# Zero-filling the unwritten rows of the expert dispatch buffer, with a new row layout per expert

A Trainium2 kernel in Tile, reviewed for correctness before it was run.

## The reference

~~~python
import numpy as np
import jax
import jax.numpy as jnp
def _softmax(x, axis=-1):
    return jax.nn.softmax(x, axis=axis)
def _gelu(x):
    return jax.nn.gelu(x, approximate=True)
def _silu(x):
    return jax.nn.silu(x)
def _sigmoid(x):
    return jax.nn.sigmoid(x)
def _layernorm(x, axis=-1, eps=1e-05):
    m = jnp.mean(x, axis=axis, keepdims=True)
    v = jnp.var(x, axis=axis, keepdims=True)
    return (x - m) / jnp.sqrt(v + eps)
def _scatter_add(tgt, idx, src, axis=0):
    return tgt.at[idx].add(src)
def _segment_sum(src, seg, n):
    return jax.ops.segment_sum(src, seg, n)
kernel_name = 'mk_seq_preln_d1_jaxref_r4_f75eec'
def setup_inputs(seed: int=0):
    np.random.seed(seed)
    _w = jnp.asarray
    def _L0_attn_setup():
        import jax, jax.numpy as jnp
        import numpy as np
        D_IN = 256
        D_OUT = 256
        key = jax.random.key(seed)
        kx, kq, kk, kv = jax.random.split(key, 4)
        x = jax.random.normal(kx, (4, 512, D_IN), dtype=jnp.float32)
        s = 1.0 / np.sqrt(D_IN)
        Wq = jax.random.uniform(kq, (D_IN, D_OUT), jnp.float32, -s, s)
        Wk = jax.random.uniform(kk, (D_IN, D_OUT), jnp.float32, -s, s)
        Wv = jax.random.uniform(kv, (D_IN, D_OUT), jnp.float32, -s, s)
        return {'x': x, 'Wq': Wq, 'Wk': Wk, 'Wv': Wv}
    _L0_attn_in = _L0_attn_setup()
    def _L0_ffn_setup():
        import jax, jax.numpy as jnp
        import numpy as np
        B, S, H = (2, 512, 256)
        E_ROUTED = 8
        TOP_K = 2
        I = 512
        key = jax.random.key(seed)
        ks = jax.random.split(key, 9)
        s = 0.02
        return {'x': jax.random.normal(ks[0], (B, S, H), dtype=jnp.float32), 'shared_gate': jax.random.normal(ks[1], (I, H), dtype=jnp.float32) * s, 'shared_up': jax.random.normal(ks[2], (I, H), dtype=jnp.float32) * s, 'shared_down': jax.random.normal(ks[3], (H, I), dtype=jnp.float32) * s, 'gate_w': jax.random.normal(ks[4], (E_ROUTED, H, I), dtype=jnp.float32) * s, 'up_w': jax.random.normal(ks[5], (E_ROUTED, H, I), dtype=jnp.float32) * s, 'down_w': jax.random.normal(ks[6], (E_ROUTED, I, H), dtype=jnp.float32) * s, 'router_w': jax.random.normal(ks[7], (E_ROUTED, H), dtype=jnp.float32) * s, 'routing_bias': jnp.zeros((E_ROUTED,), dtype=jnp.float32)}
    _L0_ffn_in = _L0_ffn_setup()
    _d = {'L0_attn_x': _L0_attn_in['x'], 'L0_attn_Wq': _L0_attn_in['Wq'], 'L0_attn_Wk': _L0_attn_in['Wk'], 'L0_attn_Wv': _L0_attn_in['Wv'], 'L0_ffn_shared_gate': _L0_ffn_in['shared_gate'], 'L0_ffn_shared_up': _L0_ffn_in['shared_up'], 'L0_ffn_shared_down': _L0_ffn_in['shared_down'], 'L0_ffn_gate_w': _L0_ffn_in['gate_w'], 'L0_ffn_up_w': _L0_ffn_in['up_w'], 'L0_ffn_down_w': _L0_ffn_in['down_w'], 'L0_ffn_router_w': _L0_ffn_in['router_w'], 'L0_ffn_routing_bias': _L0_ffn_in['routing_bias']}
    _x0 = _d['L0_attn_x']
    _d['L0_attn_x'] = jax.random.normal(jax.random.fold_in(jax.random.key(seed), 1), (8, 512, 256), dtype=_x0.dtype)
    del _x0
    return _d
def reference(L0_attn_x, L0_attn_Wq, L0_attn_Wk, L0_attn_Wv, L0_ffn_shared_gate, L0_ffn_shared_up, L0_ffn_shared_down, L0_ffn_gate_w, L0_ffn_up_w, L0_ffn_down_w, L0_ffn_router_w, L0_ffn_routing_bias):
    def _L0_attn_ref(x, Wq, Wk, Wv):
        import jax, jax.numpy as jnp
        import numpy as np
        D_IN = 256
        D_OUT = 256
        n = x.shape[1]
        q = jnp.einsum('bnd,de->bne', x, Wq)
        k = jnp.einsum('bnd,de->bne', x, Wk)
        v = jnp.einsum('bnd,de->bne', x, Wv)
        scores = jnp.einsum('bqe,bke->bqk', q, k)
        causal = jnp.tril(jnp.ones((n, n), dtype=bool))
        scores = jnp.where(causal, scores, -jnp.inf)
        attn = jax.nn.softmax(scores / jnp.sqrt(jnp.float32(k.shape[-1])), axis=-1)
        return jnp.einsum('bqk,bke->bqe', attn, v)
    def _L0_ffn_ref(x, shared_gate, shared_up, shared_down, gate_w, up_w, down_w, router_w, routing_bias):
        import jax, jax.numpy as jnp
        import numpy as np
        B, S, H = (2, 512, 256)
        E_ROUTED = 8
        TOP_K = 2
        I = 512
        b, s, h = x.shape
        shared = jnp.einsum('bsi,hi->bsh', jax.nn.silu(jnp.einsum('bsh,ih->bsi', x, shared_gate)) * jnp.einsum('bsh,ih->bsi', x, shared_up), shared_down)
        logits = jnp.einsum('bsh,eh->bse', x, router_w) + routing_bias
        probs = jax.nn.sigmoid(logits)
        scores, indices = jax.lax.top_k(probs, TOP_K)
        scores = scores / jnp.sum(scores, axis=-1, keepdims=True)
        t = b * s
        xf = x.reshape(t, h)
        idx = indices.reshape(t, TOP_K)
        sc = scores.reshape(t, TOP_K)
        w = jnp.zeros((t, E_ROUTED), dtype=x.dtype)
        w = w.at[jnp.arange(t)[:, None], idx].add(sc)
        g = jax.nn.silu(jnp.einsum('th,ehi->tei', xf, gate_w))
        u = jnp.einsum('th,ehi->tei', xf, up_w)
        combined = jnp.einsum('tei,eih,te->th', g * u, down_w, w)
        return shared + combined.reshape(b, s, h)
    x = L0_attn_x
    x = x + _L0_attn_ref(_layernorm(x, axis=-1), L0_attn_Wq, L0_attn_Wk, L0_attn_Wv)
    x = x + _L0_ffn_ref(_layernorm(x, axis=-1), L0_ffn_shared_gate, L0_ffn_shared_up, L0_ffn_shared_down, L0_ffn_gate_w, L0_ffn_up_w, L0_ffn_down_w, L0_ffn_router_w, L0_ffn_routing_bias)
    return x
_drawn_inputs = setup_inputs
def setup_inputs(seed=0):
    import zlib
    import numpy as np
    out = dict(_drawn_inputs(seed))
    spreads = {'L0_ffn_routing_bias': (0.0, 0.8)}
    factors = {'L0_ffn_gate_w': 3.398,
     'L0_ffn_up_w': 3.355,
     'L0_ffn_down_w': 3.355,
     'L0_ffn_router_w': 3.923,
     'L0_ffn_shared_gate': 2.858,
     'L0_ffn_shared_up': 2.692,
     'L0_ffn_shared_down': 2.703}
    for name, (base, spread) in spreads.items():
        noise = np.random.default_rng([zlib.crc32(name.encode()), seed]).standard_normal(out[name].shape)
        drawn = base * np.exp(spread * noise) if base else spread * noise
        out[name] = jnp.asarray(drawn.astype(out[name].dtype))
    for name, factor in factors.items():
        out[name] = (out[name] * factor).astype(out[name].dtype)
    return out
~~~

## The kernel before

This version produced NaN or inf:

~~~text
NonfiniteError: rows_h_75 has 17152 nan elements, 52.34375%
~~~

~~~python
from contextlib import ExitStack
import concourse.bass as bass
import concourse.tile as tile
from concourse import mybir
from concourse.bass import ds, ts
from concourse.masks import make_causal_mask, make_identity, make_upper_triangular
from concourse._compat import with_exitstack
F32 = mybir.dt.float32
I32 = mybir.dt.int32
AF = mybir.ActivationFunctionType
ALU = mybir.AluOpType
AX = mybir.AxisListType
PSUM = bass.MemoryType.PSUM
DRAM = bass.MemoryType.DRAM
P = 128
EPS = 1e-5
MASKED = -1e30
IN_TABLE = "the table's entries are worked out below from counts of tokens, and lie within these bounds for any counts"
@with_exitstack
def kernel_body(
    ctx: ExitStack,
    tc: tile.TileContext,
    x: bass.AP,
    wq: bass.AP,
    wk: bass.AP,
    wv: bass.AP,
    sh_gate: bass.AP,
    sh_up: bass.AP,
    sh_down: bass.AP,
    gate_w: bass.AP,
    up_w: bass.AP,
    down_w: bass.AP,
    router: bass.AP,
    r_bias: bass.AP,
    out: bass.AP,
):
    nc = tc.nc
    B, S, D = x.shape
    E, _, I = gate_w.shape
    TOP = 2
    NT = S // P
    ND = D // P
    NI = I // P
    NALL = B * NT
    T = B * S
    NS = (TOP * T + E * (P - 1)) // P
    ROWS = E * T + NS * P
    WE = 2 * ND * I + NI * D
    EARLY = B // 2
    RS = 1.0 / D ** 0.5
    assert D == 256, "the scale of the scores is a power of two, so it goes into q exactly"
    const = ctx.enter_context(tc.tile_pool(name="const", bufs=1))
    keep = ctx.enter_context(tc.tile_pool(name="keep", bufs=1))
    small = ctx.enter_context(tc.tile_pool(name="small", bufs=4))
    dram = ctx.enter_context(tc.tile_pool(name="dram", bufs=1, space=DRAM))
    ps_t = ctx.enter_context(tc.tile_pool(name="ps_t", bufs=2, space=PSUM))
    ps_m = ctx.enter_context(tc.tile_pool(name="ps_m", bufs=4, space=PSUM))
    ps_o = ctx.enter_context(tc.tile_pool(name="ps_o", bufs=2, space=PSUM))
    rows_h = dram.tile([ROWS, D], F32, tag="rows_h", name="rows_h")
    rows_y = dram.tile([NS * P, D], F32, tag="rows_y", name="rows_y")
    x2_d = [dram.tile([P, NT, D], F32, tag=f"x2d{b}", name=f"x2d{b}") for b in range(B)]
    sh_d = [dram.tile([P, NT, D], F32, tag=f"shd{b}", name=f"shd{b}") for b in range(EARLY)]
    hT_d = {b: dram.tile([P, ND, S], F32, tag=f"hTd{b}", name=f"hTd{b}") for b in range(EARLY, B)}
    w_qkv = []
    for n, w in (("q", wq), ("k", wk), ("v", wv)):
        t = const.tile([P, ND, D], F32, tag=f"w{n}", name=f"w{n}")
        nc.scalar.dma_start(out=t, in_=w.rearrange("(c p) e -> p c e", p=P))
        w_qkv.append(t)
    wq_sb, wk_sb, wv_sb = w_qkv
    r_sb = const.tile([P, ND, E], F32, tag="router", name="r_sb")
    nc.scalar.dma_start(out=r_sb, in_=router.rearrange("(c p) e -> p c e", p=P))
    bias_sb = const.tile([P, NT, E], F32, tag="bias", name="bias_sb")
    for c in range(NT):
        nc.scalar.dma_start(out=bias_sb[:, c, :], in_=r_bias.to_broadcast([P, E]))
    ident = const.tile([P, P], F32, tag="ident", name="ident")
    make_identity(nc, ident)
    causal = const.tile([P, P], F32, tag="causal", name="causal")
    make_causal_mask(nc, causal, MASKED)
    minus_half = const.tile([P, NT], F32, tag="mhalf", name="minus_half")
    nc.gpsimd.memset(minus_half, -0.5)
    before = const.tile([P, P], F32, tag="before", name="before")
    make_upper_triangular(nc, before, 1.0, diag=False)
    ones = const.tile([P, P], F32, tag="ones", name="ones")
    nc.gpsimd.memset(ones, 1.0)
    order = const.tile([P, NT, E], F32, tag="order", name="order")
    base = const.tile([P, NT, E], F32, tag="base", name="base")
    for e in range(E):
        nc.gpsimd.memset(order[:, :, e : e + 1], float(E - e))
        nc.gpsimd.memset(base[:, :, e : e + 1], float(e * T))
    steps = const.tile([P, E, NALL], F32, tag="steps", name="steps")
    nc.gpsimd.iota(steps, pattern=[[0, E], [P, NALL]], base=0, channel_multiplier=0,
                   allow_small_or_imprecise_dtypes=True)
    slot_no = const.tile([P, NS, E], F32, tag="slot_no", name="slot_no")
    nc.gpsimd.iota(slot_no, pattern=[[1, NS], [0, E]], base=0, channel_multiplier=0,
                   allow_small_or_imprecise_dtypes=True)
    w_all = keep.tile([P, E * WE], F32, tag="w_all", name="w_all")
    w_sh = keep.tile([P, WE], F32, tag="w_sh", name="w_sh")
    def load_expert(dst, g, u, d):
        gu = ND * I
        nc.sync.dma_start(out=dst[:, :gu].rearrange("p (c i) -> p c i", c=ND), in_=g.rearrange("(c p) i -> p c i", p=P))
        nc.sync.dma_start(out=dst[:, gu : 2 * gu].rearrange("p (c i) -> p c i", c=ND), in_=u.rearrange("(c p) i -> p c i", p=P))
        nc.sync.dma_start(out=dst[:, 2 * gu :].rearrange("p (c h) -> p c h", c=NI), in_=d.rearrange("(c p) h -> p c h", p=P))
    run = keep.tile([P, NT + 1, E], F32, tag="run", name="run")
    nc.gpsimd.memset(run, 0.0)
    hots = [keep.tile([P, NALL, E], F32, tag=f"hot{r}", name=f"hot{r}") for r in range(TOP)]
    tops = [keep.tile([P, NALL], F32, tag=f"top{r}", name=f"top{r}") for r in range(TOP)]
    slots = [keep.tile([P, NALL], F32, tag=f"slot{r}", name=f"slot{r}") for r in range(TOP)]
    def stats_of(mv, src, c):
        st = small.tile([P, 6], F32, tag="bnst", name="bnst")
        nc.vector.bn_stats(out=st, in_=src)
        nc.vector.bn_aggr(out=mv[:, c, :], in_=st)
    def rstd_of(mv):
        var = small.tile([P, NT], F32, tag="var", name="var")
        nc.vector.tensor_scalar_add(var, mv[:, :, 1], EPS)
        rstd = small.tile([P, NT], F32, tag="rstd", name="rstd")
        nc.gpsimd.tensor_tensor(out=rstd, in0=var, in1=minus_half, op=ALU.pow)
        return rstd
    with ExitStack() as first:
        work = first.enter_context(tc.tile_pool(name="work", bufs=2))
        def load_x(b):
            t = work.tile([P, NT, D], F32, tag="x", name=f"x{b}", bufs=2)
            src = x[b].rearrange("(c p) d -> p c d", p=P)
            for c in range(NT):
                nc.sync.dma_start(out=t[:, c, :], in_=src[:, c, :])
            return t
        def normalized_T(mv, xb, dst, tag, bufs):
            rstd = rstd_of(mv)
            rows = []
            for c in range(NT):
                xn = work.tile([P, D], F32, tag=tag, name=tag, bufs=bufs)
                nc.vector.tensor_scalar(
                    out=xn, in0=xb[:, c, :],
                    scalar1=mv[:, c, 0:1], scalar2=rstd[:, c : c + 1],
                    op0=ALU.subtract, op1=ALU.mult,
                )
                rows.append(xn)
            for k in range(ND):
                pt = ps_t.tile([P, S], F32, tag="t", name="pt")
                for c in range(NT):
                    nc.tensor.transpose(pt[:, ts(c, P)], rows[c][:, ts(k, P)], ident)
                nc.scalar.copy(dst[:, k, :], pt)
            return rows
        def project(xb):
            mv = small.tile([P, NT, 2], F32, tag="mv", name="mv")
            for c in range(NT):
                stats_of(mv, xb[:, c, :], c)
            xT = work.tile([P, ND, S], F32, tag="xT", name="xT", bufs=1)
            normalized_T(mv, xb, xT, "xn", 4)
            qT = work.tile([P, ND, S], F32, tag="qT", name="qT")
            kT = work.tile([P, ND, S], F32, tag="kT", name="kT")
            v = work.tile([P, NT, D], F32, tag="v", name="v")
            for w, dst in ((wq_sb, qT), (wk_sb, kT)):
                for m in range(ND):
                    pm = ps_m.tile([P, S], F32, tag="m", name="pm")
                    for k in range(ND):
                        nc.tensor.matmul(
                            pm, lhsT=w[:, k, ts(m, P)], rhs=xT[:, k, :],
                            start=(k == 0), stop=(k == ND - 1),
                        )
                    if dst is qT:
                        nc.scalar.activation(dst[:, m, :], pm, AF.Copy, scale=RS)
                    else:
                        nc.vector.tensor_copy(dst[:, m, :], pm)
            for c in range(NT):
                pm = ps_m.tile([P, D], F32, tag="m", name="pm")
                for k in range(ND):
                    nc.tensor.matmul(
                        pm, lhsT=xT[:, k, ts(c, P)], rhs=wv_sb[:, k, :],
                        start=(k == 0), stop=(k == ND - 1),
                    )
                nc.vector.tensor_copy(v[:, c, :], pm)
            return qT, kT, v
        def scores(i, qT, kT):
            n = (i + 1) * P
            sc = ps_m.tile([P, S], F32, tag="m", name="sc")
            for k in range(ND):
                nc.tensor.matmul(
                    sc[:, :n], lhsT=qT[:, k, ts(i, P)], rhs=kT[:, k, :n],
                    start=(k == 0), stop=(k == ND - 1),
                )
            nc.vector.tensor_tensor(out=sc[:, ts(i, P)], in0=sc[:, ts(i, P)], in1=causal, op=ALU.add)
            top = small.tile([P, 1], F32, tag="top", name="top")
            nc.vector.tensor_reduce(out=top, in_=sc[:, :n], axis=AX.X, op=ALU.max, negate=True)
            ex = work.tile([P, S], F32, tag="ex", name="ex")
            tot = small.tile([P, 1], F32, tag="tot", name="tot")
            nc.scalar.activation(ex[:, :n], sc[:, :n], AF.Exp, bias=top, accum_out=tot)
            inv = small.tile([P, 1], F32, tag="inv", name="inv")
            nc.vector.reciprocal(inv, tot)
            return ex, inv
        def attend(xb, i, ex, inv, v, mv):
            n = (i + 1) * P
            pt = ps_t.tile([P, S], F32, tag="t", name="pt")
            for j in range(i + 1):
                nc.tensor.transpose(pt[:, ts(j, P)], ex[:, ts(j, P)], ident)
            exT = work.tile([P, S], F32, tag="exT", name="exT")
            nc.scalar.copy(exT[:, :n], pt[:, :n])
            av = ps_o.tile([P, D], F32, tag="o", name="av")
            for j in range(i + 1):
                nc.tensor.matmul(
                    av, lhsT=exT[:, ts(j, P)], rhs=v[:, j, :], start=(j == 0), stop=(j == i)
                )
            nc.vector.scalar_tensor_tensor(
                out=xb[:, i, :], in0=av, scalar=inv, in1=xb[:, i, :], op0=ALU.mult, op1=ALU.add
            )
            stats_of(mv, xb[:, i, :], i)
        def route(b, hT):
            pl = ps_o.tile([P, NT, E], F32, tag="o", name="pl")
            for c in range(NT):
                for k in range(ND):
                    nc.tensor.matmul(
                        pl[:, c, :], lhsT=hT[:, k, ts(c, P)], rhs=r_sb[:, k, :],
                        start=(k == 0), stop=(k == ND - 1),
                    )
            wide = [P, NT, E]
            prob = small.tile(wide, F32, tag="prob", name="prob")
            nc.vector.tensor_tensor(out=prob, in0=pl, in1=bias_sb, op=ALU.add)
            nc.scalar.activation(prob, prob, AF.Exp, scale=-1.0)
            nc.vector.tensor_scalar_add(prob, prob, 1.0)
            nc.vector.reciprocal(prob, prob)
            here = ts(b, NT)
            for r in range(TOP):
                top, hot = tops[r][:, here], hots[r][:, here, :]
                nc.vector.tensor_reduce(out=top, in_=prob, axis=AX.X, op=ALU.max)
                nc.vector.tensor_tensor(
                    out=hot, in0=prob, in1=top.unsqueeze(2).to_broadcast(wide), op=ALU.is_equal
                )
                nc.vector.tensor_tensor(out=hot, in0=hot, in1=order, op=ALU.mult)
                win = small.tile([P, NT], F32, tag="win", name="win")
                nc.vector.tensor_reduce(out=win, in_=hot, axis=AX.X, op=ALU.max)
                nc.vector.tensor_tensor(
                    out=hot, in0=order, in1=win.unsqueeze(2).to_broadcast(wide), op=ALU.is_equal
                )
                if r == 0:
                    nc.vector.scalar_tensor_tensor(
                        out=prob, in0=hot, scalar=-2.0, in1=prob, op0=ALU.mult, op1=ALU.add
                    )
            mask = small.tile(wide, F32, tag="mask", name="mask")
            nc.vector.tensor_tensor(out=mask, in0=hots[0][:, here, :], in1=hots[1][:, here, :], op=ALU.add)
            if b:
                nc.vector.tensor_copy(run[:, 0, :], run[:, NT, :])
            for c in range(NT):
                nc.vector.tensor_tensor(out=run[:, c + 1, :], in0=run[:, c, :], in1=mask[:, c, :], op=ALU.add)
            pp = ps_o.tile(wide, F32, tag="o", name="pp")
            nc.tensor.matmul(pp, lhsT=before, rhs=mask, start=True, stop=False)
            nc.tensor.matmul(pp, lhsT=ones, rhs=run[:, :NT, :], start=False, stop=True)
            place = small.tile(wide, F32, tag="place", name="place")
            nc.vector.tensor_tensor(out=place, in0=pp, in1=base, op=ALU.add)
            at = small.tile([P, TOP, NT], I32, tag="at", name="at")
            for r in range(TOP):
                pick = small.tile(wide, F32, tag="pick", name="pick")
                nc.vector.tensor_tensor(out=pick, in0=place, in1=hots[r][:, here, :], op=ALU.mult)
                nc.vector.tensor_reduce(out=slots[r][:, here], in_=pick, axis=AX.X, op=ALU.add)
                nc.vector.tensor_copy(at[:, r, :], slots[r][:, here])
            return at
        def dispatch(at, rows):
            for c in range(NT):
                for r in range(TOP):
                    nc.gpsimd.indirect_dma_start(
                        out=rows_h[:, :], out_offset=bass.IndirectOffsetOnAxis(ap=at[:, r, c : c + 1], axis=0),
                        in_=rows[c], in_offset=None,
                    )
        def shared_beside(b, half, hT):
            n = S // 2
            at = ds(half * n, n)
            gu = ND * I
            hid = work.tile([P, NI, n], F32, tag="hid", name="hid", bufs=1)
            for m in range(NI):
                pg = ps_m.tile([P, 2, n], F32, tag="m", name="pg")
                for w in range(2):
                    for k in range(ND):
                        nc.tensor.matmul(
                            pg[:, w, :], lhsT=w_sh[:, ds(w * gu + k * I + m * P, P)], rhs=hT[:, k, at],
                            start=(k == 0), stop=(k == ND - 1),
                        )
                sg = work.tile([P, n], F32, tag="sg", name="sg")
                nc.scalar.activation(sg, pg[:, 0, :], AF.Tanh, scale=0.5)
                nc.vector.scalar_tensor_tensor(
                    out=sg, in0=sg, scalar=1.0, in1=pg[:, 0, :], op0=ALU.add, op1=ALU.mult
                )
                nc.vector.tensor_tensor(out=hid[:, m, :], in0=pg[:, 1, :], in1=sg, op=ALU.mult)
            for j in range(n // P):
                po = ps_o.tile([P, D], F32, tag="o", name="po")
                for m in range(NI):
                    nc.tensor.matmul(
                        po, lhsT=hid[:, m, ts(j, P)], rhs=w_sh[:, ds(2 * gu + m * D, D)],
                        start=(m == 0), stop=(m == NI - 1),
                    )
                sh = work.tile([P, D], F32, tag="sh", name="sh")
                nc.scalar.activation(sh, po, AF.Copy, scale=0.5)
                nc.sync.dma_start(out=sh_d[b][:, half * (n // P) + j, :], in_=sh)
        xb = load_x(0)
        made = project(xb)
        load_expert(w_sh, sh_gate, sh_up, sh_down)
        waiting = []
        for b in range(B):
            qT, kT, v = made
            nxt = load_x(b + 1) if b + 1 < B else None
            if b < E:
                load_expert(w_all[:, ts(b, WE)], gate_w[b], up_w[b], down_w[b])
            mv = small.tile([P, NT, 2], F32, tag="mv2", name="mv2")
            sc = scores(0, qT, kT)
            for i in range(NT):
                ahead = scores(i + 1, qT, kT) if i + 1 < NT else None
                if ahead is None and nxt is not None:
                    made = project(nxt)
                attend(xb, i, *sc, v, mv)
                sc = ahead
            nc.sync.dma_start(out=x2_d[b], in_=xb)
            hT = work.tile([P, ND, S], F32, tag="hT", name="hT", bufs=3)
            rows = normalized_T(mv, xb, hT, "hn", 8)
            dispatch(route(b, hT), rows)
            if b < EARLY:
                waiting += [(b, 0, hT), (b, 1, hT)]
            else:
                nc.sync.dma_start(out=hT_d[b], in_=hT)
            if waiting:
                shared_beside(*waiting.pop(0))
        while waiting:
            shared_beside(*waiting.pop(0))
    pc = ps_o.tile([P, E], F32, tag="o", name="pc")
    nc.tensor.matmul(pc, lhsT=ones, rhs=run[:, NT, :], start=True, stop=True)
    count = keep.tile([P, E], F32, tag="count", name="count")
    nc.vector.tensor_copy(count, pc)
    more = keep.tile([P, E, NALL], F32, tag="more", name="more")
    nc.vector.tensor_tensor(
        out=more, in0=count.unsqueeze(2).to_broadcast([P, E, NALL]), in1=steps, op=ALU.is_gt
    )
    tiles = keep.tile([P, E], F32, tag="tiles", name="tiles")
    nc.vector.tensor_reduce(out=tiles, in_=more, axis=AX.X, op=ALU.add)
    ends = keep.tile([P, E], F32, tag="ends", name="ends")
    nc.vector.tensor_tensor_scan(ends, ones[:, :E], tiles, 0.0, ALU.mult, ALU.add)
    by_tile = [P, NS, E]
    past = keep.tile(by_tile, F32, tag="past", name="past")
    nc.vector.tensor_tensor(out=past, in0=ends.unsqueeze(1).to_broadcast(by_tile), in1=slot_no, op=ALU.is_le)
    whose = keep.tile([P, NS], F32, tag="whose", name="whose")
    nc.vector.tensor_reduce(out=whose, in_=past, axis=AX.X, op=ALU.add)
    nc.vector.tensor_tensor(out=past, in0=past, in1=tiles.unsqueeze(1).to_broadcast(by_tile), op=ALU.mult)
    start = keep.tile([P, NS], F32, tag="start", name="start")
    nc.vector.tensor_reduce(out=start, in_=past, axis=AX.X, op=ALU.add)
    nc.vector.tensor_tensor(out=start, in0=slot_no[:, :, 0], in1=start, op=ALU.subtract)
    nc.vector.tensor_scalar(out=start, in0=start, scalar1=float(P), scalar2=None, op0=ALU.mult)
    table = keep.tile([P, 2, NS], I32, tag="table", name="table")
    nc.vector.scalar_tensor_tensor(
        out=table[:, 0, :], in0=whose, scalar=float(T), in1=start, op0=ALU.mult, op1=ALU.add
    )
    nc.vector.tensor_scalar(
        out=table[:, 1, :], in0=whose, scalar1=float(E - 1), scalar2=float(WE), op0=ALU.min, op1=ALU.mult
    )
    wide = [P, NALL, E]
    shift = keep.tile([P, E], F32, tag="shift", name="shift")
    nc.vector.tensor_tensor(out=shift, in0=ends, in1=tiles, op=ALU.subtract)
    nc.vector.scalar_tensor_tensor(
        out=shift, in0=shift, scalar=float(P), in1=base[:, 0, :], op0=ALU.mult, op1=ALU.subtract
    )
    both = keep.tile([P, NALL], F32, tag="both", name="both")
    nc.vector.tensor_tensor(out=both, in0=tops[0], in1=tops[1], op=ALU.add)
    nc.vector.reciprocal(both, both)
    lies = []
    for r in range(TOP):
        moved = keep.tile(wide, F32, tag="moved", name="moved")
        nc.vector.tensor_tensor(out=moved, in0=hots[r], in1=shift.unsqueeze(1).to_broadcast(wide), op=ALU.mult)
        by = keep.tile([P, NALL], F32, tag="by", name="by")
        nc.vector.tensor_reduce(out=by, in_=moved, axis=AX.X, op=ALU.add)
        lie = keep.tile([P, NALL], I32, tag=f"lie{r}", name=f"lie{r}")
        nc.vector.tensor_tensor(out=lie, in0=slots[r], in1=by, op=ALU.add)
        nc.vector.tensor_tensor(out=tops[r], in0=tops[r], in1=both, op=ALU.mult)
        lies.append(lie)
    late = ctx.enter_context(tc.tile_pool(name="late", bufs=2))
    gu = ND * I
    def fetch(t):
        row = nc.sync.value_load(table[0:1, 0, t : t + 1])
        row = nc.s_assert_within(row, 0, ROWS - P, skip_runtime_bounds_check_because=IN_TABLE)
        h = late.tile([P, D], F32, tag="h", name="h", bufs=4)
        nc.sync.dma_start(out=h, in_=rows_h[ds(row, P), :])
        return h
    def expert_up(t, h):
        w = nc.tensor.value_load(table[0:1, 1, t : t + 1])
        w = nc.s_assert_within(w, 0, (E - 1) * WE, skip_runtime_bounds_check_because=IN_TABLE)
        pt = ps_t.tile([P, D], F32, tag="t", name="pt")
        for k in range(ND):
            nc.tensor.transpose(pt[:, ts(k, P)], h[:, ts(k, P)], ident)
        hT = late.tile([P, D], F32, tag="hTt", name="hTt")
        nc.scalar.copy(hT, pt)
        pg = ps_m.tile([P, I], F32, tag="m", name="pg")
        pu = ps_m.tile([P, I], F32, tag="m", name="pu")
        for dst, off in ((pg, 0), (pu, gu)):
            for k in range(ND):
                nc.tensor.matmul(
                    dst, lhsT=hT[:, ts(k, P)], rhs=w_all[:, ds(w + (off + k * I), I)],
                    start=(k == 0), stop=(k == ND - 1),
                )
        sg = late.tile([P, I], F32, tag="sgt", name="sgt")
        nc.scalar.activation(sg, pg, AF.Silu)
        hid = late.tile([P, I], F32, tag="hidt", name="hidt")
        nc.vector.tensor_tensor(out=hid, in0=pu, in1=sg, op=ALU.mult)
        return w, hid
    def expert_down(t, w, hid):
        pt = ps_t.tile([P, I], F32, tag="t", name="pt")
        for m in range(NI):
            nc.tensor.transpose(pt[:, ts(m, P)], hid[:, ts(m, P)], ident)
        hidT = late.tile([P, I], F32, tag="hidT", name="hidT")
        nc.vector.tensor_copy(hidT, pt)
        po = ps_o.tile([P, D], F32, tag="o", name="po")
        for m in range(NI):
            nc.tensor.matmul(
                po, lhsT=hidT[:, ts(m, P)], rhs=w_all[:, ds(w + (2 * gu + m * D), D)],
                start=(m == 0), stop=(m == NI - 1),
            )
        y = late.tile([P, D], F32, tag="y", name="y", bufs=3)
        nc.vector.tensor_copy(y, po)
        nc.sync.dma_start(out=rows_y[ts(t, P), :], in_=y)
    AHEAD = 3
    fetched = [fetch(t) for t in range(AHEAD)]
    pending = None
    for t in range(NS):
        if t + AHEAD < NS:
            fetched.append(fetch(t + AHEAD))
        up = expert_up(t, fetched[t])
        if pending is not None:
            expert_down(*pending)
        pending = (t, *up)
    expert_down(*pending)
    def hidden(b):
        hT = late.tile([P, ND, S], F32, tag="hTl", name="hTl")
        nc.sync.dma_start(out=hT, in_=hT_d[b])
        hid = late.tile([P, NI, S], F32, tag="hidl", name="hidl")
        for m in range(NI):
            pg = ps_m.tile([P, S], F32, tag="m", name="pg")
            pu = ps_m.tile([P, S], F32, tag="m", name="pu")
            for dst, off in ((pg, 0), (pu, gu)):
                for k in range(ND):
                    nc.tensor.matmul(
                        dst, lhsT=w_sh[:, ds(off + k * I + m * P, P)], rhs=hT[:, k, :],
                        start=(k == 0), stop=(k == ND - 1),
                    )
            sg = late.tile([P, S], F32, tag="sgl", name="sgl", bufs=3)
            nc.scalar.activation(sg, pg, AF.Silu)
            nc.vector.tensor_tensor(out=hid[:, m, :], in0=pu, in1=sg, op=ALU.mult)
        return hid
    def total(b, c, sh):
        n = b * NT + c
        x2 = late.tile([P, D], F32, tag="x2", name="x2", bufs=3)
        nc.sync.dma_start(out=x2, in_=x2_d[b][:, c, :])
        for r in range(TOP):
            g = late.tile([P, D], F32, tag=f"g{r}", name=f"g{r}", bufs=3)
            nc.gpsimd.indirect_dma_start(
                out=g, out_offset=None, in_=rows_y[:, :],
                in_offset=bass.IndirectOffsetOnAxis(ap=lies[r][:, n : n + 1], axis=0),
            )
            nc.vector.scalar_tensor_tensor(
                out=x2, in0=g, scalar=tops[r][:, n : n + 1], in1=x2, op0=ALU.mult, op1=ALU.add
            )
        nc.vector.tensor_tensor(out=x2, in0=sh, in1=x2, op=ALU.add)
        nc.sync.dma_start(out=out[b, ts(c, P), :], in_=x2)
    def early_total(b, c):
        sh = late.tile([P, D], F32, tag="shl", name="shl", bufs=3)
        nc.sync.dma_start(out=sh, in_=sh_d[b][:, c, :])
        total(b, c, sh)
    def down(b, hid):
        for c in range(NT):
            po = ps_o.tile([P, D], F32, tag="o", name="po")
            for m in range(NI):
                nc.tensor.matmul(
                    po, lhsT=hid[:, m, ts(c, P)], rhs=w_sh[:, ds(2 * gu + m * D, D)],
                    start=(m == 0), stop=(m == NI - 1),
                )
            total(b, c, po)
    for b in range(EARLY, B):
        hid = hidden(b)
        for c in range(NT):
            early_total(b - EARLY, c)
        down(b, hid)
def kernel(**inputs):
    import numpy as _np
    import concourse.bacc as _bacc
    import concourse.tile as _tile
    from concourse import mybir as _mybir
    from concourse.bass_utils import run_bass_kernel_spmd as _run
    given = {k: _np.asarray(v) for k, v in inputs.items()}
    laid = {
        "x": given["L0_attn_x"],
        "wq": given["L0_attn_Wq"],
        "wk": given["L0_attn_Wk"],
        "wv": given["L0_attn_Wv"],
        "sh_gate": given["L0_ffn_shared_gate"].T,
        "sh_up": given["L0_ffn_shared_up"].T,
        "sh_down": given["L0_ffn_shared_down"].T,
        "gate_w": given["L0_ffn_gate_w"],
        "up_w": given["L0_ffn_up_w"],
        "down_w": given["L0_ffn_down_w"],
        "router": given["L0_ffn_router_w"].T,
        "r_bias": given["L0_ffn_routing_bias"].reshape(1, -1),
    }
    nc = _bacc.Bacc("TRN2", target_bir_lowering=False, num_devices=1)
    arrays, args = {}, []
    for name, a in laid.items():
        a = _np.ascontiguousarray(a)
        arrays[f"in_{name}_dram"] = a
        args.append(nc.dram_tensor(f"in_{name}_dram", a.shape, _mybir.dt.from_np(a.dtype), kind="ExternalInput").ap())
    out = nc.dram_tensor("out_0_dram", given["L0_attn_x"].shape, F32, kind="ExternalOutput").ap()
    with _tile.TileContext(nc) as tc:
        kernel_body(tc, *args, out)
    r = _run(nc, [arrays], core_ids=[0])
    return r.results[0]["out_0_dram"]
~~~

## The change

The dispatch buffer `rows_h` was read in whole 128-row tiles, although an expert's last tile is only partly filled by scattered tokens and surplus slots read rows that no token reaches. The new layout gives each expert `OWN = T + P` rows and puts `SPARE` tiles behind the last expert for the surplus slots. The spare tiles are zeroed at the start. Once the token counts are known, 128 rows of zeros are written directly after each expert's last token, so every row that `fetch` reads holds either a token or zero.

~~~diff
--- before.py
+++ after.py
@@ -43,9 +43,11 @@
     NI = I // P
     NALL = B * NT
     T = B * S
     NS = (TOP * T + E * (P - 1)) // P
-    ROWS = E * T + NS * P
+    OWN = T + P
+    SPARE = NS - TOP * T // P
+    ROWS = E * OWN + SPARE * P
     WE = 2 * ND * I + NI * D
     EARLY = B // 2
     RS = 1.0 / D ** 0.5
     assert D == 256, "the scale of the scores is a power of two, so it goes into q exactly"
@@ -85,15 +87,19 @@
     order = const.tile([P, NT, E], F32, tag="order", name="order")
     base = const.tile([P, NT, E], F32, tag="base", name="base")
     for e in range(E):
         nc.gpsimd.memset(order[:, :, e : e + 1], float(E - e))
-        nc.gpsimd.memset(base[:, :, e : e + 1], float(e * T))
+        nc.gpsimd.memset(base[:, :, e : e + 1], float(e * OWN))
     steps = const.tile([P, E, NALL], F32, tag="steps", name="steps")
     nc.gpsimd.iota(steps, pattern=[[0, E], [P, NALL]], base=0, channel_multiplier=0,
                    allow_small_or_imprecise_dtypes=True)
     slot_no = const.tile([P, NS, E], F32, tag="slot_no", name="slot_no")
     nc.gpsimd.iota(slot_no, pattern=[[1, NS], [0, E]], base=0, channel_multiplier=0,
                    allow_small_or_imprecise_dtypes=True)
+    zeros = const.tile([P, D], F32, tag="zeros", name="zeros")
+    nc.gpsimd.memset(zeros, 0.0)
+    for s in range(SPARE):
+        nc.scalar.dma_start(out=rows_h[ds(E * OWN + s * P, P), :], in_=zeros)
     w_all = keep.tile([P, E * WE], F32, tag="w_all", name="w_all")
     w_sh = keep.tile([P, WE], F32, tag="w_sh", name="w_sh")
     def load_expert(dst, g, u, d):
         gu = ND * I
@@ -320,8 +326,14 @@
     pc = ps_o.tile([P, E], F32, tag="o", name="pc")
     nc.tensor.matmul(pc, lhsT=ones, rhs=run[:, NT, :], start=True, stop=True)
     count = keep.tile([P, E], F32, tag="count", name="count")
     nc.vector.tensor_copy(count, pc)
+    blank = keep.tile([P, E], I32, tag="blank", name="blank")
+    nc.vector.tensor_tensor(out=blank, in0=count, in1=base[:, 0, :], op=ALU.add)
+    for e in range(E):
+        row = nc.sync.value_load(blank[0:1, e : e + 1])
+        row = nc.s_assert_within(row, e * OWN, e * OWN + T, skip_runtime_bounds_check_because=IN_TABLE)
+        nc.sync.dma_start(out=rows_h[ds(row, P), :], in_=zeros)
     more = keep.tile([P, E, NALL], F32, tag="more", name="more")
     nc.vector.tensor_tensor(
         out=more, in0=count.unsqueeze(2).to_broadcast([P, E, NALL]), in1=steps, op=ALU.is_gt
     )
@@ -340,9 +352,9 @@
     nc.vector.tensor_tensor(out=start, in0=slot_no[:, :, 0], in1=start, op=ALU.subtract)
     nc.vector.tensor_scalar(out=start, in0=start, scalar1=float(P), scalar2=None, op0=ALU.mult)
     table = keep.tile([P, 2, NS], I32, tag="table", name="table")
     nc.vector.scalar_tensor_tensor(
-        out=table[:, 0, :], in0=whose, scalar=float(T), in1=start, op0=ALU.mult, op1=ALU.add
+        out=table[:, 0, :], in0=whose, scalar=float(OWN), in1=start, op0=ALU.mult, op1=ALU.add
     )
     nc.vector.tensor_scalar(
         out=table[:, 1, :], in0=whose, scalar1=float(E - 1), scalar2=float(WE), op0=ALU.min, op1=ALU.mult
     )
~~~

## The check

The check is the build for the chip, then a run in the instruction-level simulator with its race detector on. The run must end, and the outputs must be finite and agree with the reference within bounds. The ways it can end:

A. it passes
B. a data race: two accesses to the same memory (SBUF, PSUM or DRAM) that nothing orders, a PSUM bank conflict among them
C. a semaphore race: a wait that different increments can meet, or an increment or clear that is not ordered with a wait and can change what the wait sees
D. deadlock or hang: instructions wait on each other for ever, whether the build finds the cycle, the simulator stops, or the run times out
E. NaN or inf turns up in an output or on the way
F. wrong values: finite, but they differ from the reference by more than the check allows
G. a read of memory that was never written or still holds another tile's data, or an access out of bounds
H. the build refuses the kernel: no space, an operand or instruction that the hardware rules do not allow, or a check of the builder such as low-precision accumulation
I. the chip stops the program with an error

## The review, before the run

Constants: T = 4096, NS = 9208 // 128 = 71, OWN = 4224, SPARE = 71 − 64 = 7, ROWS = 33792 + 896 = 34688.

**Row coverage.** Expert e's tokens occupy `e*OWN .. e*OWN+count-1`. Its last tile ends at most 127 rows later, and `rows_h[ds(row, P), :]` zeroes 128 rows from `count`. With count ≤ T the write ends inside the expert's own region. Surplus slots have `whose` = 8 and start at `8*OWN + (t - total)*P`. Since total ≥ 64, t − total ≤ 6, so the last read ends at row 34688. This is safe and closes the earlier NaN.

**Consistency of the layout.** `base`, the table's `scalar=float(OWN)` and `shift` (which subtracts `base[:, 0, :]`) all use the new stride. `lies` is therefore still the expert's first tile times 128 plus the place. All integers stay far below 2^24. Safe.

**Order on `rows_h`.** The spare writes on the scalar queue precede the scatters, whose output is `rows_h[:, :]`. The blank writes follow the scatters, and the fetches follow the blanks. All are accesses to one tracked tile, so semaphores order them. The blank rows do not meet any token rows. Safe.

**`zeros` and `blank`.** `zeros` is memset before its first DMA and never rewritten. `blank` is int32, like `table`, and is loaded by the same kind of `value_load`. Safe.

**Slots.** `h` has 4 buffers for AHEAD = 3. PSUM uses 2 + 4 + 2 banks, and `pg` of [P, 2, 256] fills exactly one. No cycle found.

**Later phase.** Zero rows give Silu(0)·0 = 0, so every row of `rows_y` is written and finite. `x2` sums the two weighted experts and the shared part. The Tanh form with 0.5 at the output equals silu. Safe.

**SBUF space, the doubtful place.** The change adds `zeros` (1024 bytes per partition) to `const` and `blank` (32) to `keep`, and shrinks nothing on chip. During the first phase `const`, `keep`, `small` and `work` are all open. Bytes per partition, unpadded:

- `const`: weights 6144, four 128×128 squares 2048, `steps` 1024, `slot_no` 71·8·4 = 2272, `zeros` 1024, the rest 464. Total 12976.
- `keep`: `w_all` 98304, `w_sh` 12288, `past` 2272, `hots` 2048, `more` and `moved` 2048, the rest 2480. Total 119440.
- `small`: 2768 with four buffers per tag.
- `work`: x 8192, xn 4096, xT 4096, qT, kT and v 24576, ex and exT 8192, hT 12288, hn 8192, hid 4096, sg and sh 4096. Total 77824.

The sum is 213008. The Trainium skill's SBUF page gives 224 KiB per partition less 16 KiB of descriptor scratch, about 208 KiB or 212992 bytes. The sum is 16 bytes over even without padding.

Rounding each tile up to 32 bytes adds 592, mostly in `small`, for 213600 and an excess of 608. The version before comes to 212544 by the same count, so it fitted with 448 bytes to spare. That agrees with its having been built and run.

The escape is that `keep` might not be charged, while `work` is open, for tags first used after `work` closes. From `count` to `lie` those tags are about 6 KiB, and without them everything fits. A pool normally reserves all its tags for its lifetime, so the refusal is more likely. The `late` phase needs only 64512 bytes where `work` needed 77824, so it is not the problem.

**Least trust:** `zeros = const.tile([P, D], ...)`, one more KiB in an SBUF that was already full.

A 0.35, B 0.03, C 0.01, D 0.02, E 0.02, F 0.03, G 0.02, H 0.51, I 0.01

Forecast: H.

## The result

The version was refused by the build.

~~~text
ValueError: Not enough space for pool "work" with 76 kb per partition, max_allocated=0 in MemoryType.SB. There was 75.25 kb per partition left
  Pool allocated at kernel.py:125
  line 514, in kernel: kernel_body(tc, *args, out)
~~~

## The repair

A later version passed the same check. Against the failing version:

~~~diff
--- before.py
+++ after.py
@@ -321,37 +321,39 @@
                 nc.sync.dma_start(out=hT_d[b], in_=hT)
             if waiting:
                 shared_beside(*waiting.pop(0))
+            xb = nxt
         while waiting:
             shared_beside(*waiting.pop(0))
+    plan = ctx.enter_context(tc.tile_pool(name="plan", bufs=1))
     pc = ps_o.tile([P, E], F32, tag="o", name="pc")
     nc.tensor.matmul(pc, lhsT=ones, rhs=run[:, NT, :], start=True, stop=True)
-    count = keep.tile([P, E], F32, tag="count", name="count")
+    count = plan.tile([P, E], F32, tag="count", name="count")
     nc.vector.tensor_copy(count, pc)
-    blank = keep.tile([P, E], I32, tag="blank", name="blank")
+    blank = plan.tile([P, E], I32, tag="blank", name="blank")
     nc.vector.tensor_tensor(out=blank, in0=count, in1=base[:, 0, :], op=ALU.add)
     for e in range(E):
         row = nc.sync.value_load(blank[0:1, e : e + 1])
         row = nc.s_assert_within(row, e * OWN, e * OWN + T, skip_runtime_bounds_check_because=IN_TABLE)
         nc.sync.dma_start(out=rows_h[ds(row, P), :], in_=zeros)
-    more = keep.tile([P, E, NALL], F32, tag="more", name="more")
+    more = plan.tile([P, E, NALL], F32, tag="more", name="more")
     nc.vector.tensor_tensor(
         out=more, in0=count.unsqueeze(2).to_broadcast([P, E, NALL]), in1=steps, op=ALU.is_gt
     )
-    tiles = keep.tile([P, E], F32, tag="tiles", name="tiles")
+    tiles = plan.tile([P, E], F32, tag="tiles", name="tiles")
     nc.vector.tensor_reduce(out=tiles, in_=more, axis=AX.X, op=ALU.add)
-    ends = keep.tile([P, E], F32, tag="ends", name="ends")
+    ends = plan.tile([P, E], F32, tag="ends", name="ends")
     nc.vector.tensor_tensor_scan(ends, ones[:, :E], tiles, 0.0, ALU.mult, ALU.add)
     by_tile = [P, NS, E]
-    past = keep.tile(by_tile, F32, tag="past", name="past")
+    past = plan.tile(by_tile, F32, tag="past", name="past")
     nc.vector.tensor_tensor(out=past, in0=ends.unsqueeze(1).to_broadcast(by_tile), in1=slot_no, op=ALU.is_le)
-    whose = keep.tile([P, NS], F32, tag="whose", name="whose")
+    whose = plan.tile([P, NS], F32, tag="whose", name="whose")
     nc.vector.tensor_reduce(out=whose, in_=past, axis=AX.X, op=ALU.add)
     nc.vector.tensor_tensor(out=past, in0=past, in1=tiles.unsqueeze(1).to_broadcast(by_tile), op=ALU.mult)
-    start = keep.tile([P, NS], F32, tag="start", name="start")
+    start = plan.tile([P, NS], F32, tag="start", name="start")
     nc.vector.tensor_reduce(out=start, in_=past, axis=AX.X, op=ALU.add)
     nc.vector.tensor_tensor(out=start, in0=slot_no[:, :, 0], in1=start, op=ALU.subtract)
     nc.vector.tensor_scalar(out=start, in0=start, scalar1=float(P), scalar2=None, op0=ALU.mult)
-    table = keep.tile([P, 2, NS], I32, tag="table", name="table")
+    table = plan.tile([P, 2, NS], I32, tag="table", name="table")
     nc.vector.scalar_tensor_tensor(
         out=table[:, 0, :], in0=whose, scalar=float(OWN), in1=start, op0=ALU.mult, op1=ALU.add
     )
@@ -359,21 +361,21 @@
         out=table[:, 1, :], in0=whose, scalar1=float(E - 1), scalar2=float(WE), op0=ALU.min, op1=ALU.mult
     )
     wide = [P, NALL, E]
-    shift = keep.tile([P, E], F32, tag="shift", name="shift")
+    shift = plan.tile([P, E], F32, tag="shift", name="shift")
     nc.vector.tensor_tensor(out=shift, in0=ends, in1=tiles, op=ALU.subtract)
     nc.vector.scalar_tensor_tensor(
         out=shift, in0=shift, scalar=float(P), in1=base[:, 0, :], op0=ALU.mult, op1=ALU.subtract
     )
-    both = keep.tile([P, NALL], F32, tag="both", name="both")
+    both = plan.tile([P, NALL], F32, tag="both", name="both")
     nc.vector.tensor_tensor(out=both, in0=tops[0], in1=tops[1], op=ALU.add)
     nc.vector.reciprocal(both, both)
     lies = []
     for r in range(TOP):
-        moved = keep.tile(wide, F32, tag="moved", name="moved")
+        moved = plan.tile(wide, F32, tag="moved", name="moved")
         nc.vector.tensor_tensor(out=moved, in0=hots[r], in1=shift.unsqueeze(1).to_broadcast(wide), op=ALU.mult)
-        by = keep.tile([P, NALL], F32, tag="by", name="by")
+        by = plan.tile([P, NALL], F32, tag="by", name="by")
         nc.vector.tensor_reduce(out=by, in_=moved, axis=AX.X, op=ALU.add)
-        lie = keep.tile([P, NALL], I32, tag=f"lie{r}", name=f"lie{r}")
+        lie = plan.tile([P, NALL], I32, tag=f"lie{r}", name=f"lie{r}")
         nc.vector.tensor_tensor(out=lie, in0=slots[r], in1=by, op=ALU.add)
         nc.vector.tensor_tensor(out=tops[r], in0=tops[r], in1=both, op=ALU.mult)
         lies.append(lie)
~~~

## Which parts matter

Each of these was run through the same check:

- only the part of the repair at lines 324 to 330 (from `while waiting:`) of the failing version: was refused by the build, as before
- the repair without its part at lines 336 to 336 (from `more = keep.tile([P, E, NALL], F32, tag="more", name="more")`) of the failing version: passed the check
- the repair without its part at lines 340 to 350 (from `tiles = keep.tile([P, E], F32, tag="tiles", name="tiles")`) of the failing version: passed the check
- the repair without its part at lines 354 to 354 (from `table = keep.tile([P, 2, NS], I32, tag="table", name="table")`) of the failing version: passed the check
- the repair without its part at lines 362 to 362 (from `shift = keep.tile([P, E], F32, tag="shift", name="shift")`) of the failing version: passed the check
- the repair without its part at lines 367 to 376 (from `both = keep.tile([P, NALL], F32, tag="both", name="both")`) of the failing version: passed the check

## Why

**The fault.** The change adds two SBUF tiles and takes none away. `zeros = const.tile([P, D], F32, ...)` costs 256 × 4 = 1024 bytes per partition. `blank = keep.tile([P, E], I32, ...)` costs 32. Both pools are open when `work` is, and there was less than that to spare.

**The arithmetic.** The tags of `work` add up to 77824 bytes, which is the message's 76 kb. The message leaves 75.25 kb, or 77056 bytes, so 768 are missing. Without the added 1056 bytes there would have been 288 to spare, which fits the earlier version having been built and run.

Counted with each tile rounded up to 32 bytes, `const` takes 12992, `keep` 119456 and `small` 3328, together 135776. Taking 208 KiB as the limit, the message implies 135936. The difference of 160 bytes is not explained by anything shown; it may be another allocation or a slightly smaller limit.

The pressure comes from lifetime. The tags from `count` to `lie` are first used after the `with ExitStack() as first:` block, when `work` is closed. Declared in `keep`, they still count against the room for `work`.

**What removes it.** The repair opens `plan` after that block and moves those tags into it. By the count this takes exactly 6144 bytes out of `keep`, so `work` fits, and `plan` later takes room that `work` has given back. This is a cure: no check is weakened, and `zeros` stays where it was.

The part runs agree with the count:

- The part at lines 324 to 330 alone moves only `count` and `blank`, 64 bytes against 768, and was refused.
- Leaving out `more` still moves 5120 bytes; it passed.
- Leaving out `tiles` to `start` still moves 3232; it passed.
- Leaving out `table` still moves 5568; it passed.
- Leaving out `shift` still moves 6112; it passed.
- Leaving out `both` to `lie` still moves 4608; it passed.

So no single one of those five parts is needed, but the first part alone is too little. The first part plus `more` would move 1088 bytes and should fit; not run.

**A second fault, unrelated to space.** The repair also adds `xb = nxt`. In the failing version, and in the one before it, `xb = load_x(0)` is never reassigned. `made = project(nxt)` moves on to the next batch, but `attend(xb, i, *sc, v, mv)`, the store to `x2_d[b]` and `normalized_T(mv, xb, hT, "hn", 8)` keep using batch 0's tile. From the second batch on, the residual would be batch 0's row plus every attention result so far.

The build's refusal hid this. By the code, the space repair without this line would give wrong values; not run, since every passing run shown keeps the first part of the repair, where the line stands. That part is therefore needed for correct output, though the runs do not test it.

## On a chip

The refused build yields no program, so the space fault itself cannot reach a chip. The limit stands for a real one: the Trainium skill, "SBUF — State Buffer", gives 224 KiB per partition with 16 KiB set apart for DMA descriptors. The missing `xb = nxt` would give wrong numbers on a chip as well; this rests on the code alone.

## The review in hindsight

The forecast was right, and the deciding step was to add up the pools open together: "The sum is 213008", against 212992. The figure of 77824 for `work` is exactly the message's 76 kb. The stated doubt, whether `keep` is charged early for its later tags, was settled as the review leaned: moving those tags out of `keep` made the kernel build.

The margin was slightly off. The review found an excess of 608 bytes and 448 spare before the change; the message implies 768 and 288.

The real flaw lies elsewhere. "`x2` sums the two weighted experts and the shared part" was followed by "Safe", with no check that `x2_d[b]` holds batch b. It was assumed that `xb` follows the batch. Looking for assignments to `xb` finds only `xb = load_x(0)`, while `nxt` goes only to `project`. Tracing the second trip of `for b in range(B):` would have shown the stale residual, and the 0.03 given to wrong values would have been far too low had the build gone through.

## What to carry to other kernels

When a change adds even one small tile, add up every pool open at the tightest point, with padding, against the usable SBUF per partition. Charge a pool for all its tags, including those first used much later, and put late tiles in a pool opened after the large one closes. A refusal at build says nothing about values: in a software-pipelined loop, check that every name meant to hold the current trip's data is reassigned.
